# A change to a kernel

A Trainium2 kernel in raw Bass. Each change is traced through the code before it is run; then its result is given, and at the end why.

## The inputs

From the reference program:

~~~python
kernel_name = 'mk_cond_seq_d2_seqx_r4_d69f15'
~~~

The reference program's inputs, by name, type and shape:

~~~text
x: float32 [16, 256, 256]
cond_1024: float32 [16, 256]
condB_cfgscale: float32 [16]
L0_cond_norm_in_w: float32 [256]
L0_cond_pre_w: float32 [256, 256]
L0_cond_harm_w: float32 [256, 16]
L0_cond_harm_b: float32 [256]
L0_cond_style_w: float32 [256, 256]
L0_cond_merge_w: float32 [256, 512]
L0_cond_merge_b: float32 [256]
L0_cond_ffn_w1: float32 [1024, 256]
L0_cond_ffn_b1: float32 [1024]
L0_cond_ffn_w2: float32 [256, 1024]
L0_cond_ffn_b2: float32 [256]
L0_cond_norm_out_w: float32 [256]
L1_cond_W_ada: float32 [256, 256]
L1_cond_b_ada: float32 [256]
L1_cond_ln1_g: float32 [256]
L1_cond_ln1_b: float32 [256]
L1_cond_Wqkv: float32 [3072, 256]
L1_cond_qn_g: float32 [64]
L1_cond_qn_b: float32 [64]
L1_cond_kn_g: float32 [64]
L1_cond_kn_b: float32 [64]
L1_cond_Wout: float32 [256, 1024]
L1_cond_mlp_g: float32 [256]
L1_cond_mlp_b: float32 [256]
L1_cond_Wgate: float32 [8, 256]
L1_cond_fc1s: float32 [8, 1024, 256]
L1_cond_b1s: float32 [8, 1024]
L1_cond_fc2s: float32 [8, 256, 1024]
L1_cond_b2s: float32 [8, 256]
~~~

## The kernel

This version passes the check below. Parts that the changes do not touch are left out, as marked.

~~~python
from contextlib import ExitStack
import numpy as np
import concourse.bass as bass
from concourse import mybir
F32 = mybir.dt.float32
F32R = mybir.dt.float32r
I32 = mybir.dt.int32
U32 = mybir.dt.uint32
ALU = mybir.AluOpType
ACT = mybir.ActivationFunctionType
AX = mybir.AxisListType.X
P = 128
NB, T, D = 16, 256, 256
TT, KT = T // P, D // P
TOKENS = NB * T
TILES = TOKENS // P
F1 = 1024
G1 = F1 // (2 * P)
H, HD = 16, 64
HW = H * HD
E, DD = 8, 1024
CAP = TOKENS // E
CC = CAP // P
G2 = DD // P
RMS_EPS, LN_EPS, NORM_EPS = 1e-6, 1e-5, 1e-12
MAGIC = 0x5F3759DF
def live(b):
    return not isinstance(b, int) or 0 <= b < NB
def wait(eng, sem, per, b, n):
    if n <= 0:
        b, n = b - 1, n + per
    if live(b):
        eng.wait_ge(sem, b * per + n)
# ... lines 34 to 55 left out
        self.before = self.base + self.n
# ... lines 57 to 62 left out
    vec = nc.vector
# ... lines 64 to 73 left out
    vec = nc.vector
# ... lines 75 to 95 left out
def product(nc, out, lhs, rhs, ks):
    n = 0
    for k in ks:
        (ah, al), (bh, bl) = lhs(k), rhs(k)
        for a, b in ((ah, bh), (ah, bl), (al, bh)):
            last = nc.tensor.matmul(out, a, b, start=(n == 0), stop=(n == 3 * len(ks) - 1))
            n += 1
    return last
def build(nc, a, out):
    top = ExitStack()
    with top:
        def sbuf(stack, name, shape, dt=F32):
            return stack.enter_context(nc.sbuf_tensor(name, shape, dt))
        def sems(stack, names):
            return [stack.enter_context(nc.semaphore(n)) for n in names.split()]
        banks = [top.enter_context(nc.psum_tensor(f"bank{i}", [P, 512], F32)) for i in range(8)]
        ident = sbuf(top, "ident", [P, P])
        hbias = sbuf(top, "hbias", [P, KT, NB])
        cols = sbuf(top, "cols", [P, 30])
        x1_rows = nc.dram_tensor("x1_rows", [TOKENS, D], F32).ap()
# ... lines 116 to 121 stand in the diff
        o_raw = landing[:, 3, :].rearrange("p (k n) -> p k n", n=D)
        att_loaded, = sems(top, "att_loaded")
        def load_attention(sp):
            for t, src in ((qk_raw, a["wqk"].rearrange("(m p) n -> p m n", p=P)), (center[:, :], a["center"]),
# ... lines 126 to 139 stand in the diff
        mrg_h, mrg_l = (sbuf(s, f"mrg_{p}", [P, 2 * KT, D], F32R) for p in "hl")
        w1_h, w1_l = (sbuf(s, f"w1_{p}", [P, KT, F1], F32R) for p in "hl")
        w2_h, w2_l = (sbuf(s, f"w2_{p}", [P, F1 // P, D], F32R) for p in "hl")
        gate = sbuf(s, "gate", [P, TT, D])
        merge_b, ffn_b2 = sbuf(s, "merge_b", [P, D]), sbuf(s, "ffn_b2", [P, D])
        with ExitStack() as u:
            raw = sbuf(u, "raw", [P, 5632])
            cond_t, silu_t = sbuf(u, "cond_t", [P, KT, NB]), sbuf(u, "silu_t", [P, KT, NB])
# ... lines 148 to 153 left out
            (consts_in, vectors_in, hi_done, lo_done, silu_done, style_done, target_done,
             ada_done, hbias_done, harm_done, gate_sum, gate_done, target_sq, links, row_done,
             row_out) = sems(u, "consts_in vectors_in hi_done lo_done silu_done "
                             "style_done target_done ada_done hbias_done harm_done gate_sum "
                             "gate_done target_sq setup_links row_done row_out")
            weights_in = sems(u, "pre_w_in merge_w_in ffn_w1_in ffn_w2_in")
            pieces = [(pre_h, pre_l, 0, KT * D, a["pre_w"], KT), (mrg_h, mrg_l, 512, 2 * KT * D, a["merge_w"], 2 * KT),
                      (w1_h, w1_l, 1536, KT * F1, a["ffn_w1"], KT), (w2_h, w2_l, 3584, F1 // P * D, a["ffn_w2"], F1 // P)]
            def low_part(eng, i):
                hi, lo, at, n, _, _ = pieces[i]
                return eng.tensor_tensor(lo[:, :, :].rearrange("p k n -> p (k n)"), raw[:, at:at + n],
                                         hi[:, :, :].rearrange("p k n -> p (k n)").bitcast(F32), ALU.subtract)
            with nc.Block() as block:
                @block.sync
                def _(sp):
                    for t, src in ((ident[:, :], a["ident"]), (harm[:, :], a["harm"]), (harm_w[:, :], a["harm_w"]),
                                   (harm_b[:, :], a["harm_b"].unsqueeze(0).to_broadcast([P, D])),
                                   (cond_t[:, :, :], a["cond"].rearrange("(k p) b -> p k b", p=P)),
                                   (style_w[:, :, :], a["style_w"].rearrange("(k p) n -> p k n", p=P)),
                                   (ada_w[:, :, :], a["W_ada"].rearrange("(k p) n -> p k n", p=P)),
                                   (cfg[:, :], a["cfg"])):
                        sp.dma_start(t, src).then_inc(consts_in, 16)
                    load_attention(sp)
                    sp.wait_ge(row_done, 1)
                    sp.dma_start(target_rows, trow[:, :]).then_inc(row_out, 16)
                    sp.wait_ge(row_out, 16)
                @block.scalar
                def _(act):
                    for (_, _, at, n, src, k), arrived in zip(pieces, weights_in):
                        act.dma_start(raw[:, at:at + n].rearrange("p (k n) -> p k n", k=k),
                                      src.rearrange("(k p) n -> p k n", p=P)).then_inc(arrived, 16)
                    act.dma_start(cols[:, :], a["cols"]).then_inc(vectors_in, 16)
                    act.dma_start(merge_b[:, :], a["merge_b"].unsqueeze(0).to_broadcast([P, D])).then_inc(vectors_in, 16)
                    act.dma_start(ffn_b2[:, :], a["ffn_b2"].unsqueeze(0).to_broadcast([P, D])).then_inc(vectors_in, 16)
                    act.wait_ge(consts_in, 16 * 8)
                    nc.scalar.activation(silu_t[:, :, :], cond_t[:, :, :], ACT.Silu).then_inc(silu_done, 1)
                    act.wait_ge(style_done, 1)
                    nc.scalar.activation(tsq[:, :], banks[0][0:NB, 0:D], ACT.Square, accum_out=tss[:, :]).then_inc(target_sq, 1)
                    for (hi, _, at, n, _, _), arrived in zip(pieces, weights_in):
                        act.wait_ge(arrived, 16)
                        nc.scalar.activation(hi[:, :, :].rearrange("p k n -> p (k n)"), raw[:, at:at + n], ACT.Copy).then_inc(hi_done, 1)
                    act.wait_ge(gate_sum, 1)
                    nc.scalar.activation(gate[:, :, :], gate[:, :, :], ACT.Sigmoid).then_inc(gate_done, 1)
                    act.wait_ge(vectors_in, 48)
                @block.gpsimd
                def _(pool):
                    for i in range(2):
                        pool.wait_ge(hi_done, i + 1)
                        low_part(nc.gpsimd, i).then_inc(lo_done, 1)
                @block.tensor
                def _(pe):
                    pe.wait_ge(consts_in, 16 * 8)
                    for k in range(KT):
                        last = nc.tensor.matmul(banks[0][0:NB, 0:D], cond_t[:, k, :], style_w[:, k, :],
                                                start=(k == 0), stop=(k == KT - 1))
                    last.then_inc(style_done, 1)
                    for t in range(TT):
                        last = nc.tensor.matmul(banks[1][:, t * D:(t + 1) * D], harm[:, t * P:(t + 1) * P], harm_w[:, :],
                                                start=True, stop=True)
                    last.then_inc(harm_done, 1)
                    pe.wait_ge(silu_done, 1)
                    for m in range(KT):
                        for k in range(KT):
                            last = nc.tensor.matmul(banks[2][:, m * NB:(m + 1) * NB], ada_w[:, k, m * P:(m + 1) * P],
                                                    silu_t[:, k, :], start=(k == 0), stop=(k == KT - 1))
                    last.then_inc(ada_done, 1)
                @block.vector
                def _(dve):
# ... lines 222 to 240 left out
                    for i in (2, 3):
                        dve.wait_ge(hi_done, i + 1)
                        low_part(nc.vector, i).then_inc(lo_done, 1)
# ... lines 244 to 258 left out
        fold_h, fold_l = (sbuf(s, f"fold_{p}", [P, KT, T], F32R) for p in "hl")
        gf = sbuf(s, "gf", [P, TT, D])
        gfs = sbuf(s, "gfs", [P, TT, D])
        blend = sbuf(s, "blend", [P, TT, D])
        bl_h, bl_l = (sbuf(s, f"bl_{p}", [P, KT, T], F32R) for p in "hl")
        y = sbuf(s, "y", [P, TT, D])
        hn = sbuf(s, "hn", [P, TT, D])
        hT = sbuf(s, "hT", [P, KT, T])
# ... lines 267 to 281 stand in the diff
            for t in range(FIRST, LOOP):
                step(t)
            with eng.Fori(0, LOOPS) as i:
                if link:
                    link.enter(i, per)
# ... lines 287 to 289 left out
            for t in range(NB - 3, LAST + 1):
                step(t)
        with nc.Block() as block:
            @block.sync
            def _(sp):
                def step(t):
                    b = t + 3
                    if live(b):
                        wait(sp, x_scaled, 1, b - 1, 1)
                        sp.dma_start(x_t[:, :, :], a["x"][bass.ds(b * T, T), :].rearrange("(t p) d -> p t d", p=P)).then_inc(x_in, 16)
                    b = t + 2
                    if live(b):
                        wait(sp, blended, 1, b - 1, 1)
                        sp.dma_start(trow_b[:, :], target_rows[bass.ds(b, 1), :].to_broadcast([P, D + 2])).then_inc(row_in, 16)
                        wait(sp, xT_lo, 1, b - 1, 1)
                        sp.dma_start(xT[:, :, :], a["xT"][bass.ds(b * D, D), :].rearrange("(k p) t -> p k t", p=P)).then_inc(xT_in, 16)
                    b = t - 1
                    if live(b):
                        wait(sp, x1_done, 1, b, 1)
                        sp.dma_start(x1_rows[bass.ds(b * T, T), :].rearrange("(t p) d -> p t d", p=P), x1[:, :, :]).then_inc(x1_out, 16)
                    b = t
# ... lines 311 to 318 stand in the diff
                    for k in range(KT):
                        for t in range(TT):
                            last = nc.tensor.transpose(bank[:, k * T + t * P:k * T + (t + 1) * P], src[:, t, k * P:(k + 1) * P], ident[:, :])
                    return last
                def pre(b):
                    wait(pe, fold_split, 1, b, 1)
                    wait(pe, gf_done, 1, b - 1, 1)
                    for t in range(TT):
                        last = product(nc, pre_bank[:, t * D:(t + 1) * D],
# ... lines 328 to 330 left out
                def ffn1(b, g):
                    wait(pe, h_split, 1, b, 1)
                    wait(pe, gelu_done, G1, b, g - 1)
# ... lines 334 to 338 left out
                def ffn2(b, t):
                    def hidden(k):
                        if t == 0 and k % 2 == 0:
                            wait(pe, hid_lo, G1, b, k // 2 + 1)
                        return hid_h[:, k, t * P:(t + 1) * P], hid_l[:, k, t * P:(t + 1) * P]
                    wait(pe, x1_done, 1, b - 1, 1)
                    product(nc, out_bank[:, t * D:(t + 1) * D], hidden,
                            lambda k: (w2_h[:, k, :], w2_l[:, k, :]), range(F1 // P)).then_inc(ffn2_done, 1)
                def merge(b):
# ... lines 348 to 350 left out
                    for t in range(TT):
                        def parts(k):
# ... lines 353 to 357 left out
                def step(t):
                    old, now, nxt, far = t - 1, t, t + 1, t + 2
# ... lines 360 to 384 left out
            def _(act):
                def gelu(b, g):
# ... lines 387 to 393 left out
                    wait(act, gelu_done, G1, b, g + 1)
                    nc.scalar.activation(hid_h[:, 2 * g:2 * g + 2, :], hid[:, 2 * g:2 * g + 2, :], ACT.Copy).then_inc(hid_hi, 1)
# ... lines 396 to 399 left out
                act.wait_ge(sums_set, 1)
                def step(t):
                    now, nxt, far, new = t, t + 1, t + 2, t + 3
                    if live(far):
                        wait(act, xn_T, 1, far, 1)
                        wait(act, folded, 1, far - 1, 1)
# ... lines 406 to 408 left out
                        last.then_inc(xnT_out, 1)
                    if live(now):
                        wait(act, h_T, 1, now, 1)
                        wait(act, h_split, 1, now - 1, 1)
                        for k in range(KT):
                            last = nc.scalar.activation(hT[:, k, :], hn_bank[:, k * T:(k + 1) * T], ACT.Copy,
                                                        scale=cols[:, NORM_OUT + k:NORM_OUT + k + 1])
                        last.then_inc(hT_out, 1)
                    if live(nxt):
                        wait(act, xT_in, 16, nxt, 16)
                        wait(act, mrg_done, 1, nxt - 1, 1)
                        nc.scalar.activation(xT_h[:, :, :], xT[:, :, :], ACT.Copy).then_inc(xT_hi, 1)
                    if live(nxt):
                        wait(act, bl_T, 1, nxt, 1)
                        nc.scalar.activation(bl_h[:, :, :].rearrange("p k t -> p (k t)"), bl_bank[:, :], ACT.Copy).then_inc(bl_hi, 1)
                    if live(new):
# ... lines 425 to 430 stand in the diff
                    if live(nxt):
                        wait(act, y_done, 1, nxt, 1)
                        squares(y, OF_Y).then_inc(y_squared, 1)
                    if live(now):
                        for g in range(G1):
                            gelu(now, g)
                steps(act, step)
            @block.gpsimd
            def _(pool):
                def hidden_low(b, g):
# ... lines 441 to 446 stand in the diff
                    if live(old):
                        hidden_low(old, G1 - 1)
                    if live(far):
                        wait(pool, padded, 1, far, 1)
                        nc.gpsimd.tensor_tensor(pair[:, :, :], xnT[:, :, 0:T + 2], xnT[:, :, 1:T + 3], ALU.add).then_inc(paired, 1)
                        wait(pool, paired, 1, far, 1)
                        wait(pool, fold_split, 1, far - 1, 1)
                        nc.gpsimd.tensor_tensor(fold[:, :, :], pair[:, :, 0:T], pair[:, :, 2:T + 2], ALU.add).then_inc(folded, 1)
                    if live(old):
                        wait(pool, x_again_in, 16, old, 16)
                        wait(pool, x1_done, 1, old - 1, 1)
                        nc.gpsimd.tensor_tensor(x_b2[:, :, :], x_again[:, :, :], ffn_b2[:, :].unsqueeze(1).to_broadcast([P, TT, D]), ALU.add).then_inc(x_kept, 1)
# ... lines 459 to 467 stand in the diff
                link = Links(dve, links)
                def split(hi, lo, src):
                    link(nc.vector.tensor_copy(hi, src))
                    return nc.vector.tensor_tensor(lo, src, hi.bitcast(F32), ALU.subtract)
                dve.wait_ge(sums_set, 1)
                def step(t):
                    old, now, nxt, far = t - 1, t, t + 1, t + 2
                    if live(now) or live(nxt) or live(far):
                        wait(dve, x_squared, 1, far, 1)
                        wait(dve, y_squared, 1, now, 1)
# ... lines 478 to 482 left out
                    if live(far):
                        wait(dve, xn_T, 1, far - 1, 1)
                        for i in range(TT):
                            last = nc.vector.tensor_scalar(xn[:, i, :], x_t[:, i, :], root[:, OF_X + i:OF_X + i + 1], None, ALU.mult)
                        last.then_inc(x_scaled, 1)
                    if live(now):
                        wait(dve, h_T, 1, now - 1, 1)
# ... lines 490 to 545 left out
TR_FILLS = [("proj", 0, 2), ("qk", 0, 4), ("qk", 1, 5), ("qk", 2, 6), ("qk", 3, 7), ("x2", 0, 8), ("h", 0, 9), ("gates", 0, 10),
# ... lines 547 to 557 left out
def attention(nc, weights, banks, ident, x1_rows, hbias, cols, x2_rows, logit, out, sbuf, sems):
    landing, qk_raw, v_raw, o_raw, center, wgate, loaded = weights
    s = ExitStack()
    with s:
        wq_h, wq_l = (sbuf(s, f"wqkv_{p}", [P, KT, 3 * HW], F32R) for p in "hl")
        wo_h, wo_l = (sbuf(s, f"wout_{p}", [P, HW // P, D], F32R) for p in "hl")
        with ExitStack() as u:
            centered, hi_done, lo_done, q_scaled = sems(u, "centered att_hi att_lo q_scaled")
            flat = lambda t: t.rearrange("p k n -> p (k n)")
            with nc.Block() as block:
                @block.tensor
                def _(pe):
                    pe.wait_ge(loaded, 80)
                    for k in range(KT):
                        for m in range(2 * HW // P):
                            last = nc.tensor.matmul(banks[k * 4 + m // 4][:, m % 4 * P:(m % 4 + 1) * P],
                                                    qk_raw[:, m, k * P:(k + 1) * P], center[:, :], start=True, stop=True)
                            if m % 4 == 3:
                                last.then_inc(centered, 1)
                @block.scalar
                def _(act):
                    act.wait_ge(loaded, 80)
                    for k in range(KT):
                        nc.scalar.activation(wq_h[:, k, 2 * HW:], v_raw[:, k, :], ACT.Copy).then_inc(hi_done, 1)
                    nc.scalar.activation(flat(wo_h[:, :, :]), flat(o_raw), ACT.Copy).then_inc(hi_done, 1)
                    for f in range(8):
                        act.wait_ge(centered, f + 1)
                        nc.scalar.activation(wq_h[:, f // 4, f % 4 * 512:(f % 4 + 1) * 512], banks[f][:, :], ACT.Copy).then_inc(hi_done, 1)
                @block.gpsimd
                def _(pool):
                    for k in range(KT):
                        pool.wait_ge(hi_done, k + 1)
                        nc.gpsimd.tensor_tensor(wq_l[:, k, 2 * HW:], v_raw[:, k, :], wq_h[:, k, 2 * HW:].bitcast(F32), ALU.subtract).then_inc(lo_done, 1)
                @block.vector
                def _(dve):
                    nc.vector.tensor_scalar(cols[:, QN_G:QN_B + 1], cols[:, QN_G:QN_B + 1], -HD ** -0.5, None, ALU.mult).then_inc(q_scaled, 1)
                    dve.wait_ge(q_scaled, 1)
                    dve.wait_ge(hi_done, 3)
                    nc.vector.tensor_tensor(flat(wo_l[:, :, :]), flat(o_raw), flat(wo_h[:, :, :]).bitcast(F32), ALU.subtract).then_inc(lo_done, 1)
                    for f in range(8):
                        dve.wait_ge(hi_done, f + 4)
                        hi = wq_h[:, f // 4, f % 4 * 512:(f % 4 + 1) * 512]
                        nc.vector.tensor_tensor(wq_l[:, f // 4, f % 4 * 512:(f % 4 + 1) * 512], banks[f][:, :], hi.bitcast(F32), ALU.subtract).then_inc(lo_done, 1)
# ... lines 601 to 627 left out
        def tr_free(eng, t, name, j):
            at = [f[:2] for f in TR_FILLS].index((name, j))
            while True:
                at -= 1
                if at < 0:
                    at, t = at + len(TR_FILLS), t - 1
                    if isinstance(t, int) and t < -2:
                        return
                n, j, _ = TR_FILLS[at]
# ... lines 637 to 652 left out
        with nc.Block() as block:
            @block.sync
            def _(sp):
                def step(t, odd):
                    b = t + 2
                    if live(b):
                        wait(sp, tr_h, 1, b - 1, 1)
                        sp.dma_start(x1[:, :, :], x1_rows[bass.ds(b * T, T), :].rearrange("(t p) d -> p t d", p=P)).then_inc(x1_in, 16)
                    b = t - 1
                    if live(b):
                        wait(sp, tr_x2, 1, b - 1, 1)
                        sp.dma_start(x2[:, :, :], x1_rows[bass.ds(b * T, T), :].rearrange("(t p) d -> p t d", p=P)).then_inc(x1_again_in, 16)
                        wait(sp, x2_done, 1, b, 1)
                        for dst in (out, x2_rows):
                            sp.dma_start(dst[bass.ds(b * T, T), :].rearrange("(t p) d -> p t d", p=P), x2[:, :, :]).then_inc(x2_stored, 16)
                steps(sp, step)
                sp.wait_ge(x2_stored, 32 * NB)
            @block.tensor
            def _(pe):
                def step(t, odd):
                    for i in range(SLOTS):
# ... lines 674 to 696 left out
                        b, h, _ = head_at(t, i, 1, odd)
# ... lines 698 to 768 left out
            def _(act):
                def step(t, odd):
                    for i in range(SLOTS):
                        b, h, _ = head_at(t, i, 3, odd)
# ... lines 773 to 776 left out
                        for name, j, slot in TR_FILLS:
# ... lines 778 to 787 left out
                            if name == "qk":
                                wait(act, tr_qk, 8, b, j + 1)
                                dst, g = (qT, QN_G) if j % 4 < 2 else (kT, KN_G)
# ... lines 791 to 825 left out
                        b, h, _ = head_at(t, i, 1, odd)
# ... lines 827 to 832 left out
            def _(pool):
# ... lines 834 to 836 left out
                def step(t, odd):
                    far, new, old = t + 2, t + 1, t - 1
# ... lines 839 to 860 left out
            def _(dve):
                link = Links(dve, links)
                def chains(t, i, spot):
                    new, far = t + 1, t + 2
# ... lines 865 to 892 left out
                def step(t, odd):
                    far, new = t + 2, t + 1
                    for i in range(SLOTS):
                        chains(t, i, 0)
                        b, h, _ = head_at(t, i, 2, odd)
                        if live(b):
                            wait(dve, pT_hi, H, b, h + 1)
                            wait(dve, pv_done, H, b, h - 1)
                            nc.vector.tensor_tensor(pT_l[h % 2][:, :, :].rearrange("p m n -> p (m n)"), pT_bank[h % 2][:, :],
                                                    pT_h[h % 2][:, :, :].rearrange("p m n -> p (m n)").bitcast(F32), ALU.subtract).then_inc(pT_lo, 1)
                        b, h, _ = head_at(t, i, 3, odd)
                        if h % 2 == 1 and live(b):
                            wait(dve, o_hi, H // 2, b, h // 2 + 1)
                            nc.vector.tensor_tensor(o_l[:, h // 2, :], o_bank[:, 0:T], o_h[:, h // 2, :].bitcast(F32), ALU.subtract).then_inc(o_lo, 1)
# ... lines 907 to 914 left out
                        if j is not None and live(b):
# ... lines 916 to 919 left out
                            else:
                                nc.vector.tensor_tensor(v_l[1 - odd][:, n, (c - QKC) * 4:(c - QKC + 1) * 4, 0:3:2, :],
                                                        chunk_bank[j % 2][:, :].rearrange("p (q h d) -> p q h d", q=4, h=2),
                                                        v_h[1 - odd][:, n, (c - QKC) * 4:(c - QKC + 1) * 4, 0:3:2, :].bitcast(F32), ALU.subtract).then_inc(v_lo, 1)
# ... lines 924 to 928 left out
                        if live(t):
                            wait(dve, exped, H, t, i + 1)
                            wait(dve, shared, H, t, i - 1)
                            nc.vector.reciprocal(share[:, i % 2, :], denom[:, i % 2, :]).then_inc(inverted, 1)
# ... lines 933 to 939 stand in the diff
        quarter, token = sbuf(s, "quarter", [P, 4]), sbuf(s, "token", [P, TILES])
        spread = sbuf(s, "spread", [32, P], F32R)
        gates = sbuf(s, "gates", [P, TILES, E])
# ... lines 943 to 961 stand in the diff
            earlier, ones = (sbuf(u, n, [P, P], mybir.dt.bfloat16) for n in ("earlier", "ones_b"))
            by_expert = sbuf(u, "by_expert", [P, 2 * P])
            junk = sbuf(u, "count_junk", [P, 3, 2 * P], mybir.dt.bfloat16)
            count, passed = sbuf(u, "count", [P, 3]), sbuf(u, "passed", [P, 3])
# ... lines 966 to 969 left out
            above_b, tied_b, chosen_b = (sbuf(u, n, [P, TILES, E], mybir.dt.bfloat16) for n in ("above_b", "tied_b", "chosen_b"))
# ... lines 971 to 973 left out
            slot_i, part_i = sbuf(u, "slot_i", [P, TILES, E], I32), sbuf(u, "part_i", [P, TILES, E], I32)
            flat = lambda t: t[:, :, :].rearrange("p t e -> p (t e)")
            (loaded, centred, exped, gated, tr_gates, counted, totalled, summed, masked, tr_masks, masks_out, ranked, chose,
             placed, links) = sems(u, "rt_loaded rt_centred rt_exped rt_gated rt_tr_gates counted totalled rt_summed masked "
                                   "tr_masks masks_out ranked chose placed route_links")
            DIGITS, TURN = 15, 3
            with nc.Block() as block:
                @block.sync
                def _(sp):
# ... lines 983 to 1006 stand in the diff
                    for i in range(2):
                        last = nc.tensor.transpose(banks[0][:, i * P:(i + 1) * P], flat(gates)[:, i * P:(i + 1) * P], ident[:, :])
                    last.then_inc(tr_gates, 1)
                    with pe.Fori(0, DIGITS // TURN) as i:
                        for k in range(TURN):
                            pe.wait_ge(counted, i * TURN + k + 1)
                            nc.tensor.matmul(banks[1][:, 0:3], tables[:, P:2 * P], count[:, :], start=True, stop=True).then_inc(totalled, 1)
                    pe.wait_ge(masked, 1)
                    for n, m in enumerate((above, tied)):
# ... lines 1016 to 1028 left out
                    nc.tensor.matmul(banks[4][:, 0:TILES * E].rearrange("p (t e) -> p t e", e=E), ones[:, :],
                                     above_n[:, :, :].to_broadcast([P, TILES, E]), start=False, stop=True).then_inc(ranked, 1)
                    pe.wait_ge(chose, 1)
                    earlier_count(banks[5], chosen_b, False).then_inc(placed, 1)
                @block.vector
                def _(dve):
# ... lines 1035 to 1038 left out
                    vec.tensor_tensor(gates[:, :, :], logit[:, :, :], wide(peak), ALU.subtract).then_inc(centred, 1)
# ... lines 1040 to 1117 left out
        rec_bank, tr_banks, fc1_bank, fc2_bank = banks[0], banks[1:3], banks[3:5], banks[5:7]
        (held, built, rec_done, rec_out, spread_done, indexed, gathered,
         gn_done, tr_done, gT_out, g_split, fc1_done, gelu_done, hid_hi, hid_lo, fc2_done, y_done, scattered, links) = sems(
            s, "held built rec_done rec_out spread_done indexed gathered "
               "gn_done tr_done gT_out g_split e_fc1_done e_gelu_done e_hid_hi e_hid_lo e_fc2_done y_out scattered expert_links")
        def there(e):
            return not isinstance(e, int) or 0 <= e < E
        def first(e):
            return isinstance(e, int) and e == 0
        def wait_e(eng, sem, per, e, n):
            if n <= 0:
                e, n = e - 1, n + per
            if there(e):
                eng.wait_ge(sem, e * per + n)
        def steps(eng, step, link=None, per=0):
            for t in range(-3, 1):
                step(t, t % 2)
            with eng.Fori(0, (E - 3) // 2) as i:
                if link:
                    link.enter(i, per)
                for odd in (1, 0):
                    step(i * 2 + (2 - odd), odd)
                if link:
                    link.leave((E - 3) // 2)
            for t in range(1 + (E - 3) // 2 * 2, E):
                step(t, t % 2)
        with nc.Block() as block:
# ... lines 1145 to 1185 stand in the diff
                        for i in range(TILES):
                            last = nc.tensor.matmul(rec_bank[0:32, 0:48], in_row[:, i, :], record[:, i, :, :].rearrange("p c n -> p (c n)"),
# ... lines 1188 to 1194 stand in the diff
                    if there(new):
                        wait_e(pe, gn_done, 1, new, 1)
                        wait_e(pe, gT_out, 1, new - 1, 1)
                        for k in range(KT):
                            for c in range(CC):
                                last = nc.tensor.transpose(tr_banks[k][:, c * P:(c + 1) * P], gn[:, c, k * P:(k + 1) * P], ident[:, :])
# ... lines 1201 to 1207 stand in the diff
                def step(t, odd):
                    new = t + 1
                    if there(t):
                        act.wait_ge(b1_in, 16)
                        for m in range(G2):
                            wait_e(act, fc1_done, G2, t, m + 1)
                            wait_e(act, hid_lo, G2, t - 1, m + 1)
                            nc.scalar.activation(hid[:, m, :], fc1_bank[m % 2][:, :], ACT.Gelu_apprx_tanh,
                                                 bias=b1[:, bass.ds(t * G2 + m, 1)]).then_inc(gelu_done, 1)
                            wait_e(act, gelu_done, G2, t, m + 1)
# ... lines 1218 to 1227 stand in the diff
                            last = nc.scalar.activation(gT[:, k, :], tr_banks[k][:, :], ACT.Identity,
                                                        bias=cols[:, MLP_B + k:MLP_B + k + 1], scale=cols[:, MLP_G + k:MLP_G + k + 1])
                        last.then_inc(gT_out, 1)
                steps(act, step)
            @block.gpsimd
            def _(pool):
                holds = Links(pool, held)
                def hold():
                    pool.wait_ge(held, holds.base + holds.n)
                    nc.gpsimd.tensor_tensor(idle[:, 1:2], idle[:, 0:1], idle[:, 0:1], ALU.add).then_inc(held, 1)
                    holds.n += 1
                nc.gpsimd.memset(idle[:, :], 0.0).then_inc(held, 1)
# ... lines 1240 to 1251 stand in the diff
                        hold()
                        for c in range(CC):
                            nc.gpsimd.indirect_dma_start(out=gx[:, c, :], out_offset=None, in_=x2_rows,
                                                         in_offset=bass.IndirectOffsetOnAxis(ap=next_index[:, c:c + 1], axis=0)).then_inc(gathered, 16)
                    if there(t):
                        wait_e(pool, scattered, 16 * CC, t - 1, 16 * CC)
                        for c in range(CC):
                            wait_e(pool, y_done, CC, t, c + 1)
# ... lines 1260 to 1263 left out
                pool.wait_ge(scattered, 16 * CC * E)
            @block.vector
            def _(dve):
                link = Links(dve, links)
                vec = nc.vector
                def weigh(t, c, odd):
                    wait_e(dve, fc2_done, CC, t, c + 2 if c % 2 == 0 else c + 1)
                    if c == 0:
                        dve.wait_ge(b2_in, 16)
                        wait_e(dve, scattered, 16 * CC, t - 1, 16 * CC)
                    link(vec.tensor_tensor(y[:, c:c + 1, :], fc2_bank[c // 2][:, c % 2 * D:(c % 2 + 1) * D].unsqueeze(1), b2[:, bass.ds(t, 1), :], ALU.add))
                    vec.tensor_scalar(yw[:, c, :], y[:, c, :], share[odd][:, c:c + 1], None, ALU.mult).then_inc(y_done, 1)
                def normalise(e, part):
                    if part == 0:
                        wait_e(dve, gathered, 16 * CC, e, 16 * CC)
# ... lines 1279 to 1282 left out
                    elif part == 2:
                        moments(nc, link, stats, mean[:, :], var[:, :], vt[:, :])
                    elif part < 6:
                        for k in range((part - 3) * 4, min(RSQRT_OPS, (part - 2) * 4)):
                            link(rsqrt_op(nc, k, var[:, :], rstd[:, :], vt[:, :]))
                    elif part == 6:
                        wait_e(dve, tr_done, 1, e - 1, 1)
                        for c in range(CC):
                            last = vec.tensor_scalar(gn[:, c, :], gx[:, c, :], mean[:, c:c + 1], rstd[:, c:c + 1], ALU.subtract, ALU.mult)
# ... lines 1292 to 1301 stand in the diff
                            wait_e(dve, fc2_done, CC, t - 1, CC)
                            vec.tensor_tensor(hid_l[:, m, :], hid[:, m, :], hid_h[:, m, :].bitcast(F32), ALU.subtract).then_inc(hid_lo, 1)
                        if there(new) and m < 6:
                            normalise(new, m)
                    if there(later):
# ... lines 1307 to 1309 left out
                    if there(new):
                        normalise(new, 6)
                        wait_e(dve, indexed, 1, new, 1)
                        wait_e(dve, y_done, CC, new - 2, CC)
                        wait_e(dve, scattered, 16 * CC, new - 2, 16 * CC)
                        link(vec.tensor_copy(share[1 - odd][:, :], next_share[:, :]))
                        link(vec.tensor_copy(index[1 - odd][:, :], next_index[:, :]))
                    if there(later):
                        wait_e(dve, spread_done, 1, later, 1)
                        wait_e(dve, gathered, 16 * CC, later - 1, 16 * CC)
# ... lines 1320 to 1324 left out
                    if there(new):
                        wait_e(dve, gT_out, 1, new, 1)
                        wait_e(dve, fc1_done, G2, t, G2)
                        link(vec.tensor_copy(g_h[:, :, :], gT[:, :, :]))
                        vec.tensor_tensor(g_l[:, :, :], gT[:, :, :], g_h[:, :, :].bitcast(F32), ALU.subtract).then_inc(g_split, 1)
# ... lines 1330 to 1354 left out
def laid_out(v):
# ... lines 1356 to 1360 left out
    halves = lambda n: [f(n)[k * P:(k + 1) * P] for k in range(f(n).shape[0] // P)]
    twice = lambda n: [np.concatenate([f(n), f(n)])]
    cols = np.stack(halves("L0_cond_norm_in_w") + halves("L0_cond_norm_out_w") + halves("L1_cond_ln1_g")
# ... lines 1364 to 1366 left out
    cols = np.concatenate([cols, np.zeros((P, 30 - cols.shape[1]), cols.dtype)], 1)
# ... lines 1368 to 1399 left out
~~~

## The check

Each version is built for the chip and then run in the instruction-level simulator with its race detector on. The run must end, and the outputs must be finite and agree with the reference within bounds. A version can fail by a data race, a semaphore race, a deadlock, NaN or inf, wrong values, a read of memory that it has not written, or a refusal by the build. The simulator fills memory that was never written with NaN and refuses most reads of bytes that still belong to an earlier tile.

## Change 1, to the kernel above

~~~diff
--- before.py
+++ after.py
@@ -116,6 +116,7 @@
         target_rows = nc.dram_tensor("target_rows", [NB, D + 2], F32).ap()
         x2_rows = nc.dram_tensor("x2_rows", [TOKENS, D], F32).ap()
         logit = sbuf(top, "logit", [P, TILES, E])
+        halves = [nc.dram_tensor(f"split_{n}", [2 * E, P, KT * DD // 2], F32).ap() for n in ("w1h", "w1l", "w2h", "w2l")]
         landing, center, wgate = sbuf(top, "landing", [P, 4, H // 2 * T]), sbuf(top, "center", [P, P]), sbuf(top, "wgate", [P, KT, E])
         qk_raw = landing[:, 0:2, :].rearrange("p i (m n) -> p (i m) n", n=D)
         v_raw = landing[:, 2, :].rearrange("p (k n) -> p k n", k=KT)
@@ -126,14 +127,14 @@
                            (v_raw, a["wv"].rearrange("(k p) n -> p k n", p=P)), (o_raw, a["wout"].rearrange("(k p) n -> p k n", p=P)),
                            (wgate[:, :, :], a["wgate"].rearrange("(k p) n -> p k n", p=P))):
                 sp.dma_start(t, src).then_inc(att_loaded, 16)
-        first_block(nc, a, banks, ident, x1_rows, hbias, cols, target_rows, load_attention, sbuf, sems)
+        first_block(nc, a, halves, banks, ident, x1_rows, hbias, cols, target_rows, load_attention, sbuf, sems)
         attention(nc, (landing, qk_raw, v_raw, o_raw, center, wgate, att_loaded), banks, ident, x1_rows, hbias, cols, x2_rows, logit,
                   out, sbuf, sems)
-        experts(nc, a, banks, ident, cols, x2_rows, logit, out, sbuf, sems)
+        experts(nc, a, halves, banks, ident, cols, x2_rows, logit, out, sbuf, sems)
 NORM_IN, NORM_OUT, LN1_G, LN1_B, B_ADA, MLP_G, MLP_B = (0, 2, 4, 6, 8, 10, 12)
 QN_G, QN_B, KN_G, KN_B = (14, 15, 16, 17)
 FFN_B1 = 18
-def first_block(nc, a, banks, ident, x1_rows, hbias, cols, target_rows, load_attention, sbuf, sems):
+def first_block(nc, a, halves, banks, ident, x1_rows, hbias, cols, target_rows, load_attention, sbuf, sems):
     s = ExitStack()
     with s:
         pre_h, pre_l = (sbuf(s, f"pre_{p}", [P, KT, D], F32R) for p in "hl")
@@ -267,15 +268,17 @@
         h_h, h_l = (sbuf(s, f"h_{p}", [P, KT, T], F32R) for p in "hl")
         hid = sbuf(s, "hid", [P, F1 // P, T])
         hid_h, hid_l = (sbuf(s, f"hid_{p}", [P, F1 // P, T], F32R) for p in "hl")
+        ew_raw = sbuf(s, "ew_raw", [P, 2 * DD])
+        ew_h, ew_l = (sbuf(s, f"ew_{p}", [P, 2 * DD], F32R) for p in "hl")
         xn_bank, pre_bank, mrg_bank, out_bank, hn_bank, bl_bank = banks[0], banks[1], banks[2], banks[3], banks[6], banks[7]
         ffn_bank = banks[4:6]
         (sums_set, x_in, xT_in, row_in, x_squared, x_scaled, x_kept, xn_T, xnT_out, padded, paired, folded, fold_split,
          pre_done, gf_done, gf_squared, dotted, blended, bl_T, bl_hi, bl_lo, xT_hi, xT_lo, mrg_done, y_done, y_squared,
          hn_done, h_T, hT_out, h_split, ffn1_done, gelu_done, hid_hi, hid_lo, ffn2_done, x1_done, x_again_in, x1_out,
-         links) = sems(s, "sums_set x_in xT_in row_in x_squared x_scaled x_kept xn_T xnT_out padded paired folded fold_split "
+         ew_in, ew_hi, ew_lo, ew_stored, links) = sems(s, "sums_set x_in xT_in row_in x_squared x_scaled x_kept xn_T xnT_out padded paired folded fold_split "
                        "pre_done gf_done gf_squared dotted blended bl_T bl_hi bl_lo xT_hi xT_lo mrg_done y_done y_squared "
                        "hn_done h_T hT_out h_split ffn1_done gelu_done hid_hi hid_lo ffn2_done x1_done x_again_in x1_out "
-                       "first_links")
+                       "ew_in ew_hi ew_lo ew_stored first_links")
         FIRST, LOOP, LAST = -3, 2, NB
         LOOPS = NB - 3 - LOOP
         def steps(eng, step, link=None, per=0):
@@ -311,8 +314,20 @@
                     if live(b):
                         wait(sp, x_kept, 1, b - 1, 1)
                         sp.dma_start(x_again[:, :, :], a["x"][bass.ds(b * T, T), :].rearrange("(t p) d -> p t d", p=P)).then_inc(x_again_in, 16)
+                    b = t - 1
+                    if live(b):
+                        wait(sp, ew_lo, 4, b, 4)
+                        for n, dst in enumerate(halves):
+                            src = (ew_h, ew_l)[n % 2][:, n // 2 * DD:(n // 2 + 1) * DD].bitcast(F32)
+                            sp.dma_start(dst[bass.ds(b, 1), :, :].rearrange("s p c -> p (s c)"), src).then_inc(ew_stored, 16)
+                    if live(t):
+                        wait(sp, ew_lo, 4, t - 1, 4)
+                        sp.dma_start(ew_raw[:, 0:DD], a["fc1s"][bass.ds(t * P, P), :]).then_inc(ew_in, 16)
+                        sp.dma_start(ew_raw[:, DD:2 * DD].rearrange("p (k n) -> p k n", n=D),
+                                     a["fc2s"][bass.ds(t * (4 * P), 4 * P), :].rearrange("(k p) n -> p k n", p=P)).then_inc(ew_in, 16)
                 steps(sp, step)
                 sp.wait_ge(x1_out, 16 * NB)
+                sp.wait_ge(ew_stored, 64 * NB)
             @block.tensor
             def _(pe):
                 def transposes(bank, src):
@@ -425,6 +440,11 @@
                         wait(act, x_in, 16, new, 16)
                         wait(act, x_scaled, 1, new - 1, 1)
                         squares(x_t, OF_X).then_inc(x_squared, 1)
+                    old = t - 1
+                    if live(old):
+                        wait(act, ew_in, 32, old, 32)
+                        wait(act, ew_stored, 64, old - 1, 64)
+                        nc.scalar.activation(ew_h[:, :], ew_raw[:, :], ACT.Copy).then_inc(ew_hi, 1)
                     if live(far):
                         wait(act, gf_done, 1, far, 1)
                         squares(gf, OF_G).then_inc(gf_squared, 1)
@@ -441,6 +461,11 @@
                     wait(pool, hid_hi, G1, b, g + 1)
                     nc.gpsimd.tensor_tensor(hid_l[:, 2 * g:2 * g + 2, :], hid[:, 2 * g:2 * g + 2, :],
                                             hid_h[:, 2 * g:2 * g + 2, :].bitcast(F32), ALU.subtract).then_inc(hid_lo, 1)
+                def weights_low(b, c):
+                    part = slice(c * 512, (c + 1) * 512)
+                    wait(pool, ew_hi, 1, b, 1)
+                    wait(pool, ew_stored, 64, b - 1, 64)
+                    nc.gpsimd.tensor_tensor(ew_l[:, part], ew_raw[:, part], ew_h[:, part].bitcast(F32), ALU.subtract).then_inc(ew_lo, 1)
                 nc.gpsimd.memset(sums[:, :], 1.0).then_inc(sums_set, 1)
                 def step(t):
                     old, now, nxt, far = t - 1, t, t + 1, t + 2
@@ -459,9 +484,13 @@
                     if live(nxt):
                         wait(pool, xT_hi, 1, nxt, 1)
                         nc.gpsimd.tensor_tensor(xT_l[:, :, :], xT[:, :, :], xT_h[:, :, :].bitcast(F32), ALU.subtract).then_inc(xT_lo, 1)
-                    if live(now):
-                        for g in range(G1 - 1):
+                    if live(old):
+                        weights_low(old, 0)
+                    for g in range(G1 - 1):
+                        if live(now):
                             hidden_low(now, g)
+                        if live(old):
+                            weights_low(old, g + 1)
                 steps(pool, step)
             @block.vector
             def _(dve):
@@ -933,7 +962,7 @@
                         chains(t, i, 5)
                 steps(dve, step, link, LINKS_ATTENTION)
 LINKS_ATTENTION = 86
-def experts(nc, a, banks, ident, cols, x2_rows, logit, out, sbuf, sems):
+def experts(nc, a, halves, banks, ident, cols, x2_rows, logit, out, sbuf, sems):
     s = ExitStack()
     with s:
         steps32, steps16 = sbuf(s, "steps32", [P, 32]), sbuf(s, "steps16", [P, 16])
@@ -943,19 +972,18 @@
         gate_h, gate_l = (sbuf(s, f"gate_{p}", [P, TILES, E], F32R) for p in "hl")
         low, high = sbuf(s, "slot_low", [P, TILES, E]), sbuf(s, "slot_high", [P, TILES, E])
         b1 = sbuf(s, "b1", [P, E * G2])
-        w1, w2 = sbuf(s, "ew1", [P, KT, DD]), sbuf(s, "ew2", [P, G2, D])
-        w1_h, w1_l = (sbuf(s, f"ew1_{p}", [P, KT, DD], F32R) for p in "hl")
-        w2_h, w2_l = (sbuf(s, f"ew2_{p}", [P, G2, D], F32R) for p in "hl")
+        w1_h, w1_l = ([sbuf(s, f"ew1_{p}{i}", [P, KT, DD], F32R) for i in range(2)] for p in "hl")
+        w2_h, w2_l = ([sbuf(s, f"ew2_{p}{i}", [P, G2, D], F32R) for i in range(2)] for p in "hl")
         b2 = sbuf(s, "eb2", [P, E, D])
-        b1_in, w1_in, w2_in, b2_in, w1_hi, w1_lo, w2_hi, w2_lo = sems(s, "b1_in w1_in w2_in b2_in w1_hi w1_lo w2_hi w2_lo")
-        def load_w1(sp, at):
-            sp.dma_start(w1[:, :, :], a["fc1s"][bass.ds(at, D), :].rearrange("(k p) n -> p k n", p=P)).then_inc(w1_in, 16)
-        def load_w2(sp, at):
-            sp.dma_start(w2[:, :, :], a["fc2s"][bass.ds(at, DD), :].rearrange("(k p) n -> p k n", p=P)).then_inc(w2_in, 16)
-        def high_part(w, w_h):
-            return nc.scalar.activation(w_h[:, :, :], w[:, :, :], ACT.Copy)
-        def low_part(w, w_h, w_l):
-            return nc.gpsimd.tensor_tensor(w_l[:, :, :], w[:, :, :], w_h[:, :, :].bitcast(F32), ALU.subtract)
+        b1_in, w1_in, w2_in, b2_in = sems(s, "b1_in w1_in w2_in b2_in")
+        def load_weights(sp, arrived, tiles, parts, e, odd):
+            for w, src in zip(tiles, parts):
+                sp.dma_start(w[odd][:, :, :].rearrange("p k n -> p (k n)").bitcast(F32).rearrange("p (s c) -> p s c", s=2),
+                             src[bass.ds(e * 2, 2), :, :].rearrange("s p c -> p s c")).then_inc(arrived, 16)
+        def load_w1(sp, e, odd):
+            load_weights(sp, w1_in, (w1_h, w1_l), halves[0:2], e, odd)
+        def load_w2(sp, e, odd):
+            load_weights(sp, w2_in, (w2_h, w2_l), halves[2:4], e, odd)
         with ExitStack() as u:
             peak, denom = sbuf(u, "peak", [P, TILES]), sbuf(u, "gate_sum", [P, TILES])
             tables = sbuf(u, "tables", [P, 4 * P])
@@ -983,24 +1011,15 @@
                     for t, src in ((tables[:, :], a["tables"]), (steps32[:, :], a["counts"][:, 0:32]), (steps16[:, :], a["counts"][:, 0:16]),
                                    (quarter[:, :], a["counts"][:, 32:36]), (token[:, :], a["counts"][:, 36:36 + TILES])):
                         sp.dma_start(t, src).then_inc(loaded, 16)
-                    load_w1(sp, 0)
-                    load_w2(sp, 0)
+                    for e in range(2):
+                        load_w1(sp, e, e)
+                        load_w2(sp, e, e)
                     sp.dma_start(b1[:, :], a["b1s"]).then_inc(b1_in, 16)
                     sp.dma_start(b2[:, :, :], a["b2s"].unsqueeze(0).to_broadcast([P, E, D])).then_inc(b2_in, 16)
                 @block.scalar
                 def _(act):
                     act.wait_ge(centred, 1)
                     nc.scalar.activation(gates[:, :, :], gates[:, :, :], ACT.Exp).then_inc(exped, 1)
-                    act.wait_ge(w1_in, 16)
-                    high_part(w1, w1_h).then_inc(w1_hi, 1)
-                    act.wait_ge(w2_in, 16)
-                    high_part(w2, w2_h).then_inc(w2_hi, 1)
-                @block.gpsimd
-                def _(pool):
-                    pool.wait_ge(w1_hi, 1)
-                    low_part(w1, w1_h, w1_l).then_inc(w1_lo, 1)
-                    pool.wait_ge(w2_hi, 1)
-                    low_part(w2, w2_h, w2_l).then_inc(w2_lo, 1)
                 @block.tensor
                 def _(pe):
                     pe.wait_ge(gated, 1)
@@ -1145,41 +1164,40 @@
             @block.sync
             def _(sp):
                 def step(t, odd):
-                    e = t + 1
-                    if there(e) and not first(e):
-                        at1, at2 = e * D, e * DD
+                    e = t + 2
+                    if there(t) and there(e):
                         if not isinstance(e, int):
-                            e, at1, at2 = sp.snap(e), sp.snap(at1), sp.snap(at2)
-                        wait_e(sp, w1_lo, 1, e - 1, 1)
-                        load_w1(sp, at1)
-                        wait_e(sp, w2_lo, 1, e - 1, 1)
-                        load_w2(sp, at2)
+                            e = sp.snap(e)
+                        wait_e(sp, fc1_done, G2, t, G2)
+                        load_w1(sp, e, odd)
+                        wait_e(sp, fc2_done, CC, t, CC)
+                        load_w2(sp, e, odd)
                 steps(sp, step)
             @block.tensor
             def _(pe):
-                def fc1(t, m):
+                def fc1(t, m, odd):
                     if m == 0:
-                        wait_e(pe, w1_lo, 1, t, 1)
+                        wait_e(pe, w1_in, 32, t, 32)
                         wait_e(pe, g_split, 1, t, 1)
                     wait_e(pe, gelu_done, G2, t, m - 1)
-                    product(nc, fc1_bank[m % 2][:, :], lambda k: (w1_h[:, k, m * P:(m + 1) * P], w1_l[:, k, m * P:(m + 1) * P]),
+                    product(nc, fc1_bank[m % 2][:, :], lambda k: (w1_h[odd][:, k, m * P:(m + 1) * P], w1_l[odd][:, k, m * P:(m + 1) * P]),
                             lambda k: (g_h[:, k, :], g_l[:, k, :]), range(KT)).then_inc(fc1_done, 1)
-                def fc2(t, c):
+                def fc2(t, c, odd):
                     def hidden(k):
                         if c == 0:
                             wait_e(pe, hid_lo, G2, t, k + 1)
                         return hid_h[:, k, c * P:(c + 1) * P], hid_l[:, k, c * P:(c + 1) * P]
                     if c == 0:
-                        wait_e(pe, w2_lo, 1, t, 1)
+                        wait_e(pe, w2_in, 32, t, 32)
                     if c % 2 == 0:
                         wait_e(pe, y_done, CC, t - 1, c + 2)
                     product(nc, fc2_bank[c // 2][:, c % 2 * D:(c % 2 + 1) * D], hidden,
-                            lambda k: (w2_h[:, k, :], w2_l[:, k, :]), range(G2)).then_inc(fc2_done, 1)
+                            lambda k: (w2_h[odd][:, k, :], w2_l[odd][:, k, :]), range(G2)).then_inc(fc2_done, 1)
                 def step(t, odd):
                     new, later = t + 1, t + 2
                     if there(t):
                         for m in range(G2):
-                            fc1(t, m)
+                            fc1(t, m, odd)
                     if there(later):
                         wait_e(pe, built, 1, later, 1)
                         wait_e(pe, indexed, 1, later - 1, 1)
@@ -1188,7 +1206,7 @@
                                                     start=(i == 0), stop=(i == TILES - 1))
                         last.then_inc(rec_done, 1)
                     if there(t):
-                        fc2(t, 0)
+                        fc2(t, 0, odd)
                     if there(later):
                         wait_e(pe, rec_out, 1, later, 1)
                         nc.tensor.matmul(rec_bank[:, 64:112], spread[:, :], rec32[:, :], start=True, stop=True).then_inc(spread_done, 1)
@@ -1201,7 +1219,7 @@
                         last.then_inc(tr_done, 1)
                     if there(t):
                         for c in range(1, CC):
-                            fc2(t, c)
+                            fc2(t, c, odd)
                 steps(pe, step)
             @block.scalar
             def _(act):
@@ -1218,10 +1236,6 @@
                             wait_e(act, fc2_done, CC, t - 1, CC)
                             nc.scalar.activation(hid_h[:, m, :], hid[:, m, :], ACT.Copy).then_inc(hid_hi, 1)
                     if there(new):
-                        if not first(new):
-                            wait_e(act, w1_in, 16, new, 16)
-                            wait_e(act, fc1_done, G2, t, G2)
-                            high_part(w1, w1_h).then_inc(w1_hi, 1)
                         wait_e(act, tr_done, 1, new, 1)
                         wait_e(act, g_split, 1, new - 1, 1)
                         for k in range(KT):
@@ -1240,12 +1254,6 @@
                 holds.n = 1
                 def step(t, odd):
                     new, later = t + 1, t + 2
-                    if there(t) and not first(t):
-                        wait_e(pool, w2_hi, 1, t, 1)
-                        low_part(w2, w2_h, w2_l).then_inc(w2_lo, 1)
-                    if there(new) and not first(new):
-                        wait_e(pool, w1_hi, 1, new, 1)
-                        low_part(w1, w1_h, w1_l).then_inc(w1_lo, 1)
                     if there(later):
                         wait_e(pool, indexed, 1, later, 1)
                         wait_e(pool, gn_done, 1, later - 1, 1)
@@ -1292,10 +1300,6 @@
                         last.then_inc(gn_done, 1)
                 def step(t, odd):
                     new, later, latest = t + 1, t + 2, t + 3
-                    if there(t) and not first(t):
-                        wait_e(dve, w2_in, 16, t, 16)
-                        wait_e(dve, fc2_done, CC, t - 1, CC)
-                        vec.tensor_copy(w2_h[:, :, :], w2[:, :, :]).then_inc(w2_hi, 1)
                     for m in range(G2):
                         if there(t):
                             wait_e(dve, hid_hi, G2, t, m + 1)
~~~

### Trace

1. Hunks in order.
   - Four DRAM tensors `halves`, each [16, 128, 1024] fp32, passed to `first_block` and `experts`.
   - `first_block` gains `ew_raw`, `ew_h`, `ew_l` (8 KiB per partition each) and semaphores `ew_in`, `ew_hi`, `ew_lo`, `ew_stored`.
   - SP stores the split weights of t-1 and loads raw weights of t.
   - ACT rounds `ew_raw` to `ew_h`; Pool computes `ew_l` in four pieces, interleaved with `hidden_low`.
   - `experts` drops raw `w1`, `w2` and the splitting semaphores; weight tiles become pairs indexed by `odd`.
   - The routing block loads experts 0 and 1; its ACT and Pool splitting is removed.
   - The expert block's SP loads e = t+2; PE waits on `w1_in` and `w2_in` at 32 per expert; ACT, Pool and DVE splitting is removed.

2. Do the indices agree? In `first_block`, `a["fc1s"][bass.ds(t * P, P), :]` for t = 0, 7, 15 takes rows 0, 896, 1920, ending at 2048 = E*D. `fc2s` takes rows t*512, ending at 8192 = E*DD. Thus slot t is half t%2 of expert t//2. For the stores, n = 0..3 gives (`ew_h`, first), (`ew_l`, first), (`ew_h`, second), (`ew_l`, second), matching w1h, w1l, w2h, w2l. The load views the tile as [P, 2, 1024]. For w1, s is k; for w2, s covers four 256-wide chunks. The bytes match, and `ds(e * 2, 2)` ends at slot 16 for e = 7. Values are placed correctly.

3. Are the operands legal? ACT and Pool touch only SBUF here. DMAs use fp32 on both sides through `bitcast(F32)`, so there is no cast on HWDGE. The `(s c)` grouping has s = 1, so it names one contiguous run per partition. Nothing here gives a refusal.

4. Space: `first_block` grows by 24 KiB. The printed tiles come to about 184 KiB with an allowance for the omitted ones, under the usable 208 KiB that the Trainium skill's SBUF page gives. `experts` goes from 48 KiB of weight tiles to 64 KiB. Tiles behind omitted lines prevent a full total, so no overflow is shown.

5. Can ACT overwrite `ew_h` or SP overwrite `ew_raw` early? At t = 0, SP skips the wait and loads slot 0; `ew_in` reaches 32. At t = 1, ACT waits for 32 and raises `ew_hi` to 1. Pool makes four increments, `ew_lo` = 4. SP waits for 4, stores four times (`ew_stored` to 64), then loads slot 1 after the same 4. At t = 2, ACT waits for `ew_in` 64 and `ew_stored` 64 before writing `ew_h`. Pool waits for `ew_stored` 64 before writing `ew_l`. Middle trip t = 8: ACT handles slot 7 after `ew_in` 256 and `ew_stored` 448. Last trip t = 16: slot 15 needs `ew_lo` 64, and the final wait is 1024. Each generation on `ew_in` and `ew_stored` is issued only after the previous full count was consumed. These buffers close.

6. Could these waits form a cycle? ACT step t needs SP step t-1 finished. That needs Pool step t-1 finished, whose last blocking inputs are `hid_hi` of t-1 for g up to 2, produced by ACT step t-1. `weights_low(old, 0)` in Pool step t comes after `xT_lo` of nxt, so the merge path is not held behind it. SP's next x load needs `x_scaled` of t+2 from DVE step t, which waits on squares from ACT step t-1. Printed edges all point backwards. No deadlock is seen.

7. Are the DRAM reads in `experts` ordered after the stores? `sp.wait_ge(ew_stored, 64 * NB)` stands at the end of `first_block`'s last SP program, long before the routing block. That closes it.

8. What went away with the removed blocks? DVE lost its wait for `fc2_done` of t-1, but the `hid_l` write keeps its own. ACT lost `fc1_done`, while its gelu loop already waits for each `fc1_done`, and the `gT` write keeps `g_split`. Pool lost only `w1_hi` and `w2_hi`. None guarded another printed buffer.

9. Are buffers reused safely in the expert block? SP waits `fc1_done` at 8t+8 before writing `w1_*[odd]` for e = t+2, which has t's parity. Likewise `fc2_done` at 4t+4 guards w2. Steps t = 0, then 1..4 in the loop, then 5 load experts 2..7. The write-after-read side holds.

10. Does `w1_in` identify the expert that landed? The routing SP runs
   `for e in range(2): load_w1(sp, e, e); load_w2(sp, e, e)`
   with no wait between them. Each `load_w1` issues two DMAs of 16, so four DMAs add to `w1_in`, 64 in all. PE at t = 0 runs `wait_e(pe, w1_in, 32, t, 32)`, a wait for 32. Could something else first require 64? The routing SP program ends after the b2 load without waiting, and the removed ACT code held its only `w1_in` wait. The block end is not a completion wait for these SP DMAs on the printed code, which writes such waits explicitly. So 32 can be composed partly of expert 1's increments.

11. Does queue order settle it? The Trainium skill's DMA page says completion is not FIFO per issuing engine, and warns that two in-flight DMAs sharing one semaphore can let the earlier wait pass before its data has landed. All four come from SP, but that is issue order only. The fault stands.

12. Does it recur? In step 1, SP waits `fc1_done` 16, implying only `w1_in` at least 64, then issues expert 3's two loads. Expert 2's may still be outstanding. PE's wait for 96 at t = 2 can then be met with increments from expert 3. The middle trip t = 3 has the same form: e = 5 is issued while e = 4 is not confirmed, and PE next waits for 160. `w2_in` repeats it at 32(t+1). The old code had one generation outstanding because each load waited for `w1_lo` of the preceding expert.

13. Ranking: the expert-weight semaphores have two generations in flight on one counter under every schedule, first at preload. In practice the early data would likely have landed by the time of the first use, so wrong values are less likely than a report on the wait itself. The associated unordered read of `w1_h[0]` is the second candidate. The forecast is a semaphore race on `w1_in`, with a pass possible only if the detector takes same-queue completions as ordered.

Verdict before the run: it fails with a semaphore race (chance of passing: 22 in 100).

### Result

The version failed with a semaphore race.

~~~text
SemaphoreRace: PE (I-10323) waits for semaphore $205 w1_in >= 32, which can be met by SP (I-9897) (incremented it to 16), SP (I-9898) (incremented it to 32) and also by SP (I-9901) (incremented it to 48), SP (I-9902) (incremented it to 64): on hardware the wait may pass after either.
~~~

## Trying a fix

Step 10 found it. PE (I-10323) waits for `w1_in` >= 32; SP (I-9897) and (I-9898) load expert 0, while (I-9901) and (I-9902) load expert 1 on that counter. `w2_in`, per step 12, has the same slip; both need a semaphore per parity.

~~~diff
--- before.py
+++ after.py
@@ -976,5 +976,6 @@
         w2_h, w2_l = ([sbuf(s, f"ew2_{p}{i}", [P, G2, D], F32R) for i in range(2)] for p in "hl")
         b2 = sbuf(s, "eb2", [P, E, D])
-        b1_in, w1_in, w2_in, b2_in = sems(s, "b1_in w1_in w2_in b2_in")
+        b1_in, b2_in = sems(s, "b1_in b2_in")
+        w1_in, w2_in = sems(s, "w1_in0 w1_in1"), sems(s, "w2_in0 w2_in1")
         def load_weights(sp, arrived, tiles, parts, e, odd):
             for w, src in zip(tiles, parts):
@@ -982,7 +983,7 @@
                              src[bass.ds(e * 2, 2), :, :].rearrange("s p c -> p s c")).then_inc(arrived, 16)
         def load_w1(sp, e, odd):
-            load_weights(sp, w1_in, (w1_h, w1_l), halves[0:2], e, odd)
+            load_weights(sp, w1_in[odd], (w1_h, w1_l), halves[0:2], e, odd)
         def load_w2(sp, e, odd):
-            load_weights(sp, w2_in, (w2_h, w2_l), halves[2:4], e, odd)
+            load_weights(sp, w2_in[odd], (w2_h, w2_l), halves[2:4], e, odd)
         with ExitStack() as u:
             peak, denom = sbuf(u, "peak", [P, TILES]), sbuf(u, "gate_sum", [P, TILES])
@@ -1178,5 +1179,5 @@
                 def fc1(t, m, odd):
                     if m == 0:
-                        wait_e(pe, w1_in, 32, t, 32)
+                        wait_e(pe, w1_in[odd], 16, t, 32 - 16 * odd)
                         wait_e(pe, g_split, 1, t, 1)
                     wait_e(pe, gelu_done, G2, t, m - 1)
@@ -1189,5 +1190,5 @@
                         return hid_h[:, k, c * P:(c + 1) * P], hid_l[:, k, c * P:(c + 1) * P]
                     if c == 0:
-                        wait_e(pe, w2_in, 32, t, 32)
+                        wait_e(pe, w2_in[odd], 16, t, 32 - 16 * odd)
                     if c % 2 == 0:
                         wait_e(pe, y_done, CC, t - 1, c + 2)
~~~

Experts 0 to 7 now wait for 32, 32, 64, 64, 96, 96, 128, 128 on their parity's semaphore. Expert t+2 is loaded only after `fc1_done` or `fc2_done` of t, hence after PE's wait for t, so its increments cannot race. Two semaphores are added, under the limit if omitted code leaves room. A second fault, in the DRAM round trip or behind omitted lines, remains possible; a pass is likely. Chance of passing: 86 in 100.

The patched version passed the check.

The run bears the repair out: the change now passes the check with no race on the weight semaphores. It was not run on a chip. The patch cures the fault at both places, `w1_in` and `w2_in`, and keeps the preload of two experts and the fetch of t+2 that the change set out to have; it costs two more semaphores and adds no wait. The message names `w1_in` alone, and the two halves of the patch were not run separately, so the fault on `w2_in` is read from the code. A semaphore per parity is one cure and not a need: issuing each load only after a wait has confirmed the load before it on that counter would also order the increments; that was not run.

## Why change 1 failed

The DMA page of the Trainium skill gives the rule: completions are not FIFO per issuing engine, and transfers in flight on one semaphore can satisfy an earlier wait. Before the change, `wait_e(sp, w1_lo, 1, e - 1, 1)` kept one generation outstanding, and `w2_lo` did the same for w2. By that page a chip could read stale weights too; not run.

The trace in hindsight. Steps 10 and 11 decided it, and both hold. Step 12's recurrence recounts correctly from t = 2 on. The result bears out step 10 on the block end for these SP loads and settles step 13's doubt about same-queue completions as far as this wait goes: the detector does not take the increments of these loads as ordered for it. Step 4 rested on left-out lines; the build accepted the space. Step 13's claim that early data would likely have landed is a guess, not run. Its claim of two generations in flight "under every schedule" goes too far: an earlier load may have landed before the next one is issued, as the "may still be outstanding" of step 12 allows. What holds under every schedule is that no wait puts expert 1's increments after those of expert 0. Its second candidate, the unordered read of `w1_h[0]`, is absent from the patched version, where only expert 0's two loads can bring that parity's semaphore to 32 before PE's first wait passes.

To carry over. Where a wait counts only some of the DMAs on a semaphore, check that every increment it does not count is ordered after that wait or after the increments that it counts. Issue order on one engine, with no wait between the DMAs, does not give that order. A load that becomes a prefetch can lose it, so check the preload as well as the steady loop.
